# A change to a kernel

A Trainium2 kernel in raw Bass. Each change is traced through the code before it is run; then its result is given, and at the end why.

## The kernel

This version passes the check below. Parts that the changes do not touch are left out, as marked.

~~~python
import concourse.bass as bass
from concourse import mybir
from contextlib import ExitStack
import numpy as np
F32 = mybir.dt.float32
F16 = mybir.dt.float16
BF16 = mybir.dt.bfloat16
U8 = mybir.dt.uint8
ALU = mybir.AluOpType
ACT = mybir.ActivationFunctionType
T_ALL, D = 2048, 512
HB = D // 128
ST = 512
NST = T_ALL // ST
CH = 128
NCH = ST // CH
NH, DK, DV = 6, 64, 128
NPAIR = NH // 2
# ... lines 19 to 26 left out
IB = INTER // 128
SUB = 32
NSUB = CH // SUB
NINST = NSUB * NCH * NH
W_SCALE = 64.0
NCP = max(16, int(INTER * D / 128.9))
NCOL = INTER * D // 128
NCR = NCOL // 128
MID = 64
NW = 8
NF = 8 + NW
NP = IB // 2
# ... lines 39 to 42 left out
def spline_shapes():
# ... lines 44 to 46 left out
    first = i.reshape(NCOL, 128)[:, 0]
    knot = (i.reshape(NCOL, 128) == first[:, None]).sum(axis=1)
    step = (NCP - 1.0) / (n - 1)
# ... lines 50 to 56 left out
    runs = [(a, b, int(first[a])) for a, b in zip(cuts[:-1], cuts[1:])]
    later = (np.arange(128)[:, None] >= knot[None, :]).astype(np.uint8).view(np.uint32)
    consts = dict(frac=frac, later=later, powers=np.concatenate([hi, lo, hi]).astype(np.float32))
    consts.update(group_shapes(knot, start, powers, step))
    return runs, consts
def group_shapes(knot, start, powers, step):
    kn = knot.reshape(INTER, HB)
    member = np.argsort(-start.reshape(INTER, HB)[:, 0], kind="stable").reshape(IB, 128)
    basis = np.zeros((128, HB, IB, HB, NF))
    sample, turn = np.zeros((IB, HB, NW)), np.zeros((IB, HB))
    for g in range(IB):
        for b in range(HB):
            k = kn[member[g], b]
            if k.max() - k.min() <= NW:
                low, high = (0, k.min()), (k.min() + NW, 128)
                single = range(k.min(), min(k.min() + NW, 128))
# ... lines 73 to 75 left out
            assert len(single) <= NW
            basis[slice(*low), b, g, b, 0:4] = powers[:, slice(*low)].T
            basis[slice(*high), b, g, b, 4:8] = powers[:, slice(*high)].T
# ... lines 79 to 85 stand in the diff
                gknot=np.ascontiguousarray(kn[member].transpose(1, 0, 2)).astype(np.float32).reshape(128, IB * HB),
                member=np.ascontiguousarray(member.T).astype(np.uint32))
class At:
    def __init__(self, reg, off):
        self.reg, self.off = reg, off
    def val(self, per, n):
        assert self.first() or self.off * per + n > 0
        return self.off * per + n if self.reg is None else self.reg * per + (self.off * per + n)
    def idx(self):
        return self.off if self.reg is None else self.reg + self.off
    def first(self):
        return self.reg is None and self.off == 0
class Steps:
    def __init__(self, per):
        self.per, self.n = per, 0
    def start(self, at):
        assert self.n in (0, self.per), (self.n, self.per)
# ... lines 103 to 143 left out
class Preparation:
    def __init__(self, nc, A, scr, P, sb, sem, stage, spline, split):
        self.nc, self.A, self.scr, self.P = nc, A, scr, P
# ... lines 147 to 150 left out
        def part(width):
# ... lines 152 to 161 left out
        self.staged = [sem(f"staged{i}") for i in range(NSTG)]
        self.ab_in, self.small_in, self.hi_done, self.lo_done = sem("ab_in"), sem("small_in"), sem("hi_done"), sem("lo_done")
        self.const_made, self.padded, self.gathered = sem("const_made"), sem("padded"), sem("gathered")
        self.ctrl_in, self.sp_step, self.coef_out = sem("ctrl_in"), sem("sp_step"), sem("coef_out")
        self.nw_ready, self.nega_ready, self.coef_hi, self.coef_lo = (
            sem("nw_ready"), sem("nega_ready"), sem("coef_hi"), sem("coef_lo"))
        self.cleared = sem("cleared")
# ... lines 169 to 171 left out
    def parts(self, i):
        P = self.P
# ... lines 174 to 183 left out
    def load_piece(self, eng, i):
        if i >= NSTG:
            eng.wait_ge(self.lo_done, self.count(i - NSTG))
        if i < len(self.pieces):
            w, c0, _ = self.pieces[i]
            src = w.rearrange("(b p) n -> p b n", p=128)[:, :, c0:c0 + 384]
        else:
            h0 = 3 * (i - len(self.pieces))
            src = self.A.Wo.rearrange("(h p) n -> p h n", p=128)[:, h0:h0 + 3, :]
        eng.dma_start(self.parts(i)[0], src).then_inc(self.staged[i % NSTG], 16)
    def load_decay_weights(self, sp):
        sp.dma_start(self.ab_stage[:, :, 0:NH], self.A.Wa.rearrange("(b p) n -> p b n", p=128)).then_inc(self.ab_in, 16)
        sp.dma_start(self.ab_stage[:, :, NH:2 * NH], self.A.Wb.rearrange("(b p) n -> p b n", p=128)).then_inc(self.ab_in, 16)
    def load_small(self, sp):
        A, P, small_in = self.A, self.P, self.small_in
        sp.dma_start(P.dtb[:], A.dt_bias.partition_broadcast(128)).then_inc(small_in, 16)
        sp.dma_start(P.nega[:], A.A_log.partition_broadcast(128)).then_inc(small_in, 16)
# ... lines 201 to 203 left out
        sp.dma_start(P.taps[:, NQK:NBLK, :], A.cwv.rearrange("(b p) t -> p b t", p=128)).then_inc(small_in, 16)
        sp.dma_start(self.nw[:], A.nw.rearrange("(p a) -> p a", a=1)).then_inc(small_in, 16)
        sp.dma_start(self.frac[:, 0, :], A.frac).then_inc(small_in, 16)
    SMALL = 16 * (2 + 2 * NPAIR + 3)
    def pad_control_points(self, sp):
        A, scr, padded = self.A, self.scr, self.padded
# ... lines 210 to 215 left out
    def gather_control_points(self, sp):
        scr, runs = self.scr, self.A.runs
        sp.wait_ge(self.padded, 12 * 16)
        for c0, c1, j0 in runs:
            src = bass.AP(tensor=scr.pad.tensor, offset=scr.pad.offset + j0,
                          ap=[[NCP + 3, 3], [1, 5], [1, c1 - c0]])
            sp.dma_start(scr.ctrl[:, :, c0:c1], src, allow_slow_non_contiguous=c1 - c0 == 1).then_inc(self.gathered, 16)
# ... lines 223 to 225 left out
    def store_coefficients(self, sp):
        sp.wait_ge(self.coef_lo, 1)
        sp.dma_start(self.scr.rows.rearrange("(q i) n -> q (i n)", q=128), self.rows).then_inc(self.coef_out, 16)
        for a in range(2):
            for part in range(2):
                sp.dma_start(self.scr.coef[part, :, a, :].rearrange("k (q r) -> q k r", r=NCR),
                             self.dsp[:, part, 4 * a:4 * a + 4, :]).then_inc(self.coef_out, 16)
    COEF_OUT = 16 * (1 + 4)
    def decay_weights_high(self, act):
        act.wait_ge(self.ab_in, 32)
        self.nc.scalar.activation(self.P.wab_hi[:], self.ab_stage[:], ACT.Copy, scale=W_SCALE).then_inc(self.hi_done, 1)
    def piece_high(self, act, i):
        act.wait_ge(self.staged[i % NSTG], 16 * (i // NSTG + 1))
        src, hi, _ = self.parts(i)
        if i == len(self.pieces):
            act.wait_ge(self.small_in, self.SMALL)
            self.nc.scalar.activation(self.nw_s[:], self.nw[:], ACT.Copy, scale=W_SCALE).then_inc(self.nw_ready, 1)
            act.wait_ge(self.nw_ready, 1)
        scale = W_SCALE if i < len(self.pieces) else self.nw_s[:]
        self.nc.scalar.activation(hi, src, ACT.Copy, scale=scale).then_inc(self.hi_done, 1)
    def decay_rates(self, act):
        P = self.P
# ... lines 248 to 250 left out
        self.nc.scalar.activation(P.nega[:], P.nega[:], ACT.Copy, scale=-1.0).then_inc(self.nega_ready, 1)
    def decay_weights_low(self, dve):
        dve.wait_ge(self.hi_done, 3)
        self.nc.vector.scalar_tensor_tensor(out=self.P.wab_lo[:], in0=self.ab_stage[:], scalar=W_SCALE, in1=self.P.wab_hi[:],
                                            op0=ALU.mult, op1=ALU.subtract).then_inc(self.lo_done, 1)
    def piece_low(self, dve, i):
        dve.wait_ge(self.hi_done, self.count(i))
        src, hi, lo = self.parts(i)
        scale = W_SCALE if i < len(self.pieces) else self.nw_s[:]
        self.nc.vector.scalar_tensor_tensor(out=lo, in0=src, scalar=scale, in1=hi,
                                            op0=ALU.mult, op1=ALU.subtract).then_inc(self.lo_done, 1)
    def spline_coefficients(self, dve):
        nc, ctrl, co, t1, t2, dcf, dsp = self.nc, self.ctrl, self.co, self.t1, self.t2, self.dcf, self.dsp
        step = [0]
        def link(ins):
            step[0] += 1
            ins.then_inc(self.sp_step, 1)
            dve.wait_ge(self.sp_step, step[0])
# ... lines 269 to 279 left out
        link(stt(out=c3, in0=t1, scalar=1.5, in1=t2, op0=ALU.mult, op1=ALU.add))
        link(nc.vector.tensor_tensor(t2, p2, p0, ALU.subtract))
        link(nc.vector.tensor_scalar(c1, t2, 0.5, None, ALU.mult))
        link(stt(out=t1, in0=p1, scalar=-2.5, in1=p0, op0=ALU.mult, op1=ALU.add))
        link(stt(out=t1, in0=p2, scalar=2.0, in1=t1, op0=ALU.mult, op1=ALU.add))
        link(stt(out=c2, in0=p3, scalar=-0.5, in1=t1, op0=ALU.mult, op1=ALU.add))
        link(nc.vector.tensor_tensor(t1, c3, u, ALU.mult))
        link(stt(out=d2, in0=t1, scalar=3.0, in1=c2, op0=ALU.mult, op1=ALU.add))
# ... lines 288 to 297 left out
        nc.vector.tensor_scalar(hi, exact, W_SCALE, None, ALU.mult).then_inc(self.coef_hi, 1)
        dve.wait_ge(self.coef_hi, 1)
        stt(out=lo, in0=exact, scalar=W_SCALE, in1=hi, op0=ALU.mult, op1=ALU.subtract).then_inc(self.coef_lo, 1)
    def constants(self, pool):
        P, const_made = self.P, self.const_made
        n = [0]
        def made(ins):
# ... lines 305 to 309 left out
        made(g.affine_select(out=P.ident[:], in_=P.ident[:], compare_op=ALU.not_equal, fill=1.0, base=0,
                             pattern=[[-1, 128]], channel_multiplier=1))
        made(g.memset(P.ones[:], 1.0))
        made(g.affine_select(out=P.after[:], in_=P.ones[:], compare_op=ALU.is_gt, fill=0.0, base=0,
                             pattern=[[-1, 128]], channel_multiplier=1))
        made(g.affine_select(out=P.upto[:], in_=P.ones[:], compare_op=ALU.is_ge, fill=0.0, base=0,
                             pattern=[[1, 128]], channel_multiplier=-1))
# ... lines 317 to 328 left out
def attend(nc, A, scr, P, nst=NST):
    uses, per = bank_uses()
    with ExitStack() as ctx:
        def sb(name, shape, dt=F32):
            return ctx.enter_context(nc.sbuf_tensor(name, shape, dt))
        def sem(name):
            return ctx.enter_context(nc.semaphore(name))
# ... lines 336 to 382 left out
        x_in, ln_step, ln_stats, ln_rstd, xn_ready = sem("x_in"), sem("ln_step"), sem("ln_stats"), sem("ln_rstd"), sem("xn_ready")
# ... lines 384 to 672 left out
        def _(dve):
# ... lines 674 to 698 left out
            def xn_parts(s, tiles):
                for t in tiles:
                    ps, d = out_of(("ln", t))
                    dve.wait_ge(xhi_ready, s.val(NCH, t + 1))
                    cols = slice(CH * t, CH * t + CH)
                    v.tensor_tensor(x_lo[:, :, cols], ps[:].rearrange("p (b c) -> p b c", b=HB), x_hi[:, :, cols],
                                    ALU.subtract).then_inc(d, 1)
            def link(ins):
                n = steps.next()
                ins.then_inc(dve_step, 1)
                dve.wait_ge(dve_step, n)
# ... lines 710 to 725 left out
            def convolve(s, blocks):
                for i in range(TAPS):
                    for n in blocks:
# ... lines 729 to 732 left out
                        src = raw[:, n % 3, i:i + ST]
# ... lines 734 to 745 left out
            last = {}
# ... lines 747 to 781 left out
            def invert_blocks(s):
                t32.start(s)
                def step(ins):
# ... lines 785 to 793 left out
                half = SUB // 2
# ... lines 795 to 877 left out
            def gated(s, c):
                dve.wait_ge(rn_ready, s.val(NCH, c + 1))
                for h in range(NH):
                    o = O[:, c % 2, h, :]
                    ins = v.scalar_tensor_tensor(out=o, in0=o, scalar=rn[:, c % 2, h:h + 1],
                                                 in1=gate[:, c, DV * h:DV * h + DV], op0=ALU.mult, op1=ALU.mult)
                ins.then_inc(og_ready, 1)
# ... lines 885 to 982 left out
        def _(act):
            sc = nc.scalar
# ... lines 985 to 1040 left out
            def silu(s, n):
# ... lines 1042 to 1049 left out
                sc.activation(dst, cv[:, n % 2, :], ACT.Silu).then_inc(silu_done, 1)
            def decay_exps(s):
                ready(act, ("sums",), s)
                tot = sums[:, 2 * NCHH:3 * NCHH].rearrange("p (c b r) -> p c b r", c=NCH, r=2)
                sc.activation(gam[:], sums[:, 0:NCHH], ACT.Exp).then_inc(dec_ready, 1)
                sc.activation(suf[:], sums[:, NCHH:2 * NCHH], ACT.Exp).then_inc(dec_ready, 1)
                for r in range(2):
                    rows = slice(DK * r, DK * r + DK)
                    sc.activation(gC[rows, :, :], tot[rows, :, :, r], ACT.Exp).then_inc(dec_ready, 1)
            def pair_exps(s, c):
                if c:
                    ready(act, ("KQ", c - 1, len(KQ_HEADS) - 1), s)
                for hf in range(2):
# ... lines 1063 to 1065 left out
                    sc.activation(E[:, hf:NH:2, :], ps[:, 0:HALF].rearrange("p (h c) -> p h c", h=3), ACT.Exp).then_inc(d, 1)
            def local(s):
# ... lines 1068 to 1097 left out
                for c in range(NCH):
# ... lines 1099 to 1102 left out
                    sc.activation(X2s[:, c % 2, :, :], ps[:, 0:64 * NH].rearrange("p (h c) -> p h c", h=NH), ACT.Copy).then_inc(d, 1)
            def q_state(s, c):
                for hf in range(2):
# ... lines 1106 to 1108 left out
                    for h in range(hf, NH, 2):
                        ins = sc.activation(O[:, c % 2, h, :], ps[:, 128 * (h // 2):128 * (h // 2) + 128], ACT.Copy,
                                            scale=gam[:, ch(c, h):ch(c, h) + 1])
                    ins.then_inc(d, 1)
            def updates(s, c):
                for hf in range(2):
# ... lines 1115 to 1117 left out
                    sc.activation(U[:, hf:NH:2, :], ps[:, 0:HALF].rearrange("p (h d) -> p h d", h=3), ACT.Copy).then_inc(d, 1)
# ... lines 1119 to 1126 left out
            def og_high(s, c):
                for hf in range(2):
# ... lines 1129 to 1131 left out
                    sc.activation(og_hi[:, hf:NH:2, :], ps[:, 0:HALF].rearrange("p (h c) -> p h c", h=3),
                                  ACT.Copy).then_inc(oghi_ready, 1)
# ... lines 1134 to 1169 left out
        def _(pool):
            g_ = nc.gpsimd
            def ln_scale(s):
                pool.wait_ge(ln_stats, s.val(1, 1))
                g_.tensor_tensor(out=rstd[:], in0=mv[:, :, 1], in1=P.mhalf[:, 0:NCH], op=ALU.pow).then_inc(ln_rstd, 1)
# ... lines 1175 to 1179 left out
            def norm_scale(s, c):
                pool.wait_ge(t6_ready, s.val(NCH, c + 1))
                g_.tensor_tensor(out=rn[:, c % 2, :], in0=t6[:, c % 2, :], in1=P.mhalf[:, 0:NH], op=ALU.pow).then_inc(rn_ready, 1)
            def halo(s, n):
                ready(pool, ("blk", n), s)
                g_.tensor_tensor(out=raw[:, n % 3, 0:TAPS - 1], in0=P.halo[:, n, :], in1=P.zeros[:], op=ALU.add).then_inc(halo_used, 1)
                pool.wait_ge(halo_used, s.val(NBLK, n + 1))
                g_.tensor_tensor(out=P.halo[:, n, :], in0=raw[:, n % 3, ST:ST + TAPS - 1], in1=P.zeros[:], op=ALU.add).then_inc(raw_ready, 1)
            def add_taps(s, n):
# ... lines 1189 to 1191 left out
                g_.tensor_tensor(out=c, in0=c, in1=tp[:, 0, :], op=ALU.add).then_inc(tap_step, 1)
                g_.tensor_tensor(out=tp[:, 1, :], in0=tp[:, 1, :], in1=tp[:, 2, :], op=ALU.add).then_inc(tap_step, 1)
                pool.wait_ge(tap_step, s.val(2 * NV, 2 * i + 2))
                g_.tensor_tensor(out=c, in0=c, in1=tp[:, 1, :], op=ALU.add).then_inc(v_conv, 1)
            def square(s, n):
                pool.wait_ge(silu_done, s.val(NBLK, n + 1))
                src = kq[:, n % NPAIR, n // NPAIR, :]
                g_.tensor_tensor(out=square_of(n), in0=src, in1=src, op=ALU.mult).then_inc(sq_ready, 1)
            def masked_g(s, c):
                if c:
                    filled(pool, ("D", c - 1, 1), s)
                g_.tensor_tensor(out=gm[:], in0=P.upto[:].unsqueeze(1).broadcast_to([128, NH, CH]),
                                 in1=g[:, c, :].unsqueeze(2).broadcast_to([128, NH, CH]), op=ALU.mult).then_inc(gm_ready, 1)
# ... lines 1205 to 1240 left out
            g_.memset(W[:], 0.0).then_inc(prep.cleared, 1)
# ... lines 1242 to 1255 left out
        def _(sp):
            def load_x(s, b):
                if b is not None:
                    sp.wait_ge(v_conv, b.val(NV, NV))
                sp.dma_start(xb[:], x_v[s.idx()]).then_inc(x_in, 16)
# ... lines 1261 to 1309 left out
            with sp.Fori(0, nst - 1) as r:
# ... lines 1311 to 1317 left out
            store_first(At(None, nst - 1))
            store_y(At(None, nst - 1), NCH - 1)
            for i in range(2):
                sp.wait_ge(y_out[i], 16 * NCH // 2 * nst)
            sp.wait_ge(spilled, 32 * nst)
# ... lines 1323 to 1326 left out
def feed(nc, A, scr, nst=NST):
    with ExitStack() as ctx:
        def sb(name, shape, dt=F32):
            return ctx.enter_context(nc.sbuf_tensor(name, shape, dt))
        def sem(name):
# ... lines 1332 to 1347 stand in the diff
        used = 0
        def part(width):
            nonlocal used
            used += width
            return room[:, used - width:used]
        cg = part(IB * ROW)
        cf = part(2 * NG * NF).rearrange("p (m c f) -> p m c f", m=2, f=NF)
        early = part(2 * NG * NW).rearrange("p (m c e) -> p m c e", m=2, e=NW)
        tables = part(NG * (2 * NW + 1))
        gknot = part(NG)
        past = part(NG * NW // 4).bitcast(U8).rearrange("p (c e) -> p c e", e=NW)
        before = part(NG * NW // 4).bitcast(U8).rearrange("p (c e) -> p c e", e=NW)
        cubic = cg.rearrange("p (c m a k) -> p c m a k", m=3, a=2, k=4)
        sample, offset = (tables[:, NG * NW * i:NG * NW * (i + 1)].rearrange("p (c e) -> p c e", e=NW) for i in range(2))
        turn = tables[:, 2 * NG * NW:]
        sg = sb("sg", [128, 2, ST])
        hh = sb("hh", [128, 2, ST])
# ... lines 1365 to 1369 left out
        ident = sb("fident", [128, 128])
        pow_in = sb("pow_in", [12, 128])
        coef = dw[0:12].rearrange("p i a d -> p (i a d)").rearrange("p (a i c) -> p a i c", a=2, c=GC)
        powers = sb("powers", [12, 128], F16)
        pg = [ctx.enter_context(nc.psum_tensor(f"pg{i}", [128, 512], F32)) for i in range(2)]
# ... lines 1375 to 1381 stand in the diff
            sem("poly_made"), sem("first_copied"), sem("picked"), sem("w_hi_made"), sem("w_made"))
        down_stored, down_in = sem("down_stored"), sem("down_in")
# ... lines 1384 to 1390 stand in the diff
        powers_ready = sem("powers_ready")
        block = ctx.enter_context(nc.Block())
        y_v = scr.y.rearrange("(s t p) d -> s t p d", t=NCH, p=128)
        o_v = A.out.rearrange("(n p) d -> n p d", p=128)
# ... lines 1395 to 1414 stand in the diff
                cols, blocks = slice(NCOL // 4 * k, NCOL // 4 * (k + 1)), slice(IB // 4 * k, IB // 4 * (k + 1))
                for row, part in ((0, 0), (4, 0), (8, 1)):
                    sp.dma_start(coef[row:row + 4, :, blocks, :].rearrange("k a i c -> k a (i c)"),
                                 scr.coef[part, :, :, cols]).then_inc(coef_in[k], 16)
                words = slice(NCOL // 16 * k, NCOL // 16 * (k + 1))
                sp.dma_start(later_in[:, words], A.later[:, words]).then_inc(coef_in[k], 16)
            def load_x(s):
                if not s.first():
                    sp.wait_ge(feat_made, s.val(NP, 0))
                sp.dma_start(x_hi[:].rearrange("p b c -> p (b c)"), scr.xh[s.idx()]).then_inc(x_in, 16)
                sp.dma_start(x_lo[:].rearrange("p b c -> p (b c)"), scr.xl[s.idx()]).then_inc(x_in, 16)
# ... lines 1426 to 1434 left out
            for k in range(4):
                bs = slice(IB // 4 * k, IB // 4 * (k + 1))
# ... lines 1437 to 1444 left out
            for i in range(2):
                sp.wait_ge(y_out[i], 16 * NCH // 2 * nst)
        @block.gpsimd
        def _(pool):
            g_ = nc.gpsimd
            def load_y(s, t):
                if not (s.first() and t < 2):
                    pool.wait_ge(y_out[t % 2], s.val(16 * NCH // 2, 16 * (t // 2)))
                pool.dma_start(yr[:, t % 2, :], y_v[s.idx(), t]).then_inc(y_in[t % 2], 16)
            def gather(out, g, src, arrived):
                pool.indirect_dma_start(out, None, src, bass.IndirectOffsetOnAxis(ap=member[:, g:g + 1], axis=0)
                                        ).then_inc(arrived, 16)
            pool.wait_ge(member_in, 16)
            for g in range(IB):
                gather(cg[:, ROW * g:ROW * (g + 1)], g, scr.rows, cubics_in)
            g_.memset(ident[:], 0.0).then_inc(ident_made, 1)
            pool.wait_ge(ident_made, 1)
            g_.affine_select(out=ident[:], in_=ident[:], compare_op=ALU.not_equal, fill=1.0, base=0,
                             pattern=[[-1, 128]], channel_multiplier=1).then_inc(ident_made, 1)
            pool.wait_ge(tables_in, 32)
            pool.wait_ge(cubics_in, 16 * IB)
            step = 0
            def link(ins):
                nonlocal step
                step += 1
                ins.then_inc(early_step, 1)
# ... lines 1471 to 1477 stand in the diff
                gather(dw[:, g].rearrange("p a n -> p (a n)"), g, scr.down, down_in)
            for t in range(NCH):
                load_y(At(None, 0), t)
            with pool.Fori(0, nst - 2) as r:
                for t in range(NCH):
                    load_y(At(r, 1), t)
            for t in range(NCH):
                load_y(At(None, nst - 1), t)
        @block.tensor
        def _(pe):
            def polynomial(q):
# ... lines 1489 to 1492 left out
                for a, ps in enumerate((pg, pu)):
                    ins = nc.tensor.matmul(ps[q % 2][:], powers[:], coef[:, a, q, :], start=True, stop=True)
                ins.then_inc(poly_made, 1)
# ... lines 1496 to 1504 stand in the diff
                ins.then_inc(feat_made, 1)
# ... lines 1506 to 1516 stand in the diff
                if not (s.first() and i < 2):
# ... lines 1518 to 1528 stand in the diff
                ps, tok = pd[t % 2], slice(CH * t, CH * t + CH)
                for i in range(IB):
                    if t == 0 and i in (0, IB - 2, IB - 1):
                        pe.wait_ge(it_ready, s.val(IB, max(i + 1, IB - 2)))
                    nc.tensor.matmul(ps[:], it_hi[:, i, tok], dw[:, i, 0, :], start=i == 0, stop=False)
# ... lines 1534 to 1558 stand in the diff
            for n in range(TURNS):
# ... lines 1560 to 1577 stand in the diff
        def _(act):
# ... lines 1579 to 1588 stand in the diff
                    act.wait_ge(w_made, q - 1)
                sc.activation(wt[:, q % 2, :], pg[q % 2][:], ACT.Copy).then_inc(first_copied, 1)
            def weight_hi(q):
                act.wait_ge(picked, q + 1)
# ... lines 1593 to 1605 stand in the diff
                if not (s.first() and i < 2):
                    act.wait_ge(h_ready, s.val(IB, i - 1))
                sc.activation(sg[:, i % 2, :], pg[i % 2][:], ACT.Silu, scale=1.0 / W_SCALE).then_inc(sg_ready, 1)
# ... lines 1609 to 1623 stand in the diff
                if 1 <= q <= IB:
                    weight_hi(q - 1)
            s0 = At(None, 0)
            for k in range(NP):
                make(2 * k)
                make(2 * k + 1)
                if k >= 1:
                    feature_hi(s0, k - 1)
            make(IB)
# ... lines 1633 to 1644 stand in the diff
            def pick(q):
                dve.wait_ge(first_copied, q + 1)
                if q % 4 == 0:
                    dve.wait_ge(coef_in[q // 4], 64)
                v.copy_predicated(wt[:, q % 2, :], later[:, q, :], pu[q % 2][:]).then_inc(picked, 1)
            def weight_lo(q):
# ... lines 1651 to 1683 stand in the diff
                dve.wait_ge(up_made, s.val(IB, i + 1))
                if not (s.first() and i < 2):
                    dve.wait_ge(it_ready, s.val(IB, i - 1))
                v.tensor_tensor(hh[:, i % 2, :], sg[:, i % 2, :], pu[i % 2][:], ALU.mult).then_inc(h_ready, 1)
            def inter_lo(s, i):
                dve.wait_ge(hi_ready, s.val(IB, i + 1))
                v.tensor_tensor(it_lo[:, i, :], hh[:, i % 2, :], it_hi[:, i, :], ALU.subtract).then_inc(it_ready, 1)
            def finish(s, t):
                dve.wait_ge(down_made, s.val(NCH, t + 1))
# ... lines 1693 to 1707 stand in the diff
            def make(q):
                if q < IB:
                    pick(q)
# ... lines 1711 to 1713 left out
            dve.wait_ge(const_in, 16)
            v.tensor_copy(powers[:], pow_in[:]).then_inc(powers_ready, 1)
            for k in range(NP):
                make(2 * k)
# ... lines 1718 to 1736 stand in the diff
        self.x = aps["x"].rearrange("a t d -> (a t) d")
        self.out = out.rearrange("a t d -> (a t) d")
        self.Wq, self.Wk, self.Wv, self.Wg, self.Wo = (aps[n] for n in ("Wq", "Wk", "Wv", "Wg", "Wo"))
# ... lines 1740 to 1743 left out
        self.basis_hi, self.basis_lo, self.tables, self.gknot, self.member = (
            aps[n] for n in ("basis_hi", "basis_lo", "tables", "gknot", "member"))
        self.runs = runs
class Scratch:
    def __init__(self, dram):
        self.pad, self.ctrl = dram("pad", [3, NCP + 3]), dram("ctrl_cols", [3, 5, NCOL])
        self.rows = dram("coef_rows", [INTER, ROW])
        self.coef = dram("coef_down", [2, 4, 2, NCOL], F16)
        self.down = dram("down_rows", [INTER, 2 * D], F16)
        self.y = dram("y_attn", [T_ALL, D])
        self.xh, self.xl = dram("xn_hi", [NST, 128, HB * ST], F16), dram("xn_lo", [NST, 128, HB * ST], F16)
        self.b, self.t, self.tt = (dram(n, [NSUB, NCH * NH, SUB, SUB]) for n in ("b_blocks", "t_blocks", "tt_blocks"))
class Persistent:
    def __init__(self, sb):
        self.w_hi, self.w_lo = sb("w_hi", [128, HB, WCOLS], F16), sb("w_lo", [128, HB, WCOLS], F16)
# ... lines 1759 to 1761 left out
        self.ident, self.ones, self.after, self.upto, self.level32 = (
            sb(n, [128, 128]) for n in ("ident", "ones", "after", "upto", "level32"))
# ... lines 1764 to 1767 left out
def build(nc, A, nst=NST):
# ... lines 1769 to 1771 left out
    with ExitStack() as ctx:
        def sb(name, shape, dt=F32):
            return ctx.enter_context(nc.sbuf_tensor(name, shape, dt))
        P = Persistent(sb)
# ... lines 1776 to 1794 left out
~~~

## The check

Each version is built for the chip and then run in the instruction-level simulator with its race detector on. The run must end, and the outputs must be finite and agree with the reference within bounds. A version can fail by a data race, a semaphore race, a deadlock, NaN or inf, wrong values, a read of memory that it has not written, or a refusal by the build. The simulator fills memory that was never written with NaN and refuses most reads of bytes that still belong to an earlier tile.

## Change 1, to the kernel above

~~~diff
--- before.py
+++ after.py
@@ -79,7 +79,7 @@
             for e, j in enumerate(single):
                 basis[j, b, g, b, 8 + e], sample[g, b, e] = 1.0, j
             turn[g, b] = high[0]
-    basis = basis.reshape(128, HB * IB * HB * NF) * W_SCALE
+    basis = basis.reshape(128, HB, NP, 128).transpose(0, 2, 1, 3).reshape(128, NP * HB * 128) * W_SCALE
     hi = basis.astype(np.float16)
     tables = np.concatenate([sample.ravel(), ((sample - MID) * step).ravel(), turn.ravel()])
     return dict(basis_hi=hi, basis_lo=(basis - hi).astype(np.float16), tables=tables.astype(np.float32),
@@ -1332,16 +1332,15 @@
             return ctx.enter_context(nc.semaphore(name))
         GC = NCOL // IB
         NG = IB * HB
-        b_hi = sb("b_hi", [128, HB, NP, 128], F16)
-        b_lo = sb("b_lo", [128, HB, NP, 128], F16)
-        c_hi = sb("c_hi", [128, 2, NP, 128], F16)
-        c_lo = sb("c_lo", [128, 2, NP, 128], F16)
+        b_hi = sb("b_hi", [128, NP, HB, 128], F16)
+        b_lo = sb("b_lo", [128, NP, HB, 128], F16)
+        c_hi = sb("c_hi", [128, 2, IB, 128], F16)
+        c_lo = sb("c_lo", [128, 2, IB, 128], F16)
         dn = sb("dn", [128, IB, 2, D], F16)
         dw = sb("dw", [128, IB, 2, D], F16)
         x_hi = sb("fx_hi", [128, HB, ST], F16)
         x_lo = sb("fx_lo", [128, HB, ST], F16)
-        f_hi = sb("f_hi", [128, NP, ST], F16)
-        f_lo = sb("f_lo", [128, NP, ST], F16)
+        f = sb("f", [128, IB, ST], F16)
         it = sb("it", [128, 2, IB, ST], F16)
         it_hi, it_lo = it[:, 0], it[:, 1]
         room = it[:].rearrange("p a i c -> p (a i c)").bitcast(F32)
@@ -1375,7 +1374,8 @@
         pu = [ctx.enter_context(nc.psum_tensor(f"pu{i}", [128, 512], F32)) for i in range(2)]
         pf = [ctx.enter_context(nc.psum_tensor(f"pf{i}", [128, 512], F32)) for i in range(2)]
         pd = [ctx.enter_context(nc.psum_tensor(f"pd{i}", [128, 512], F32)) for i in range(2)]
-        const_in, basis_in, member_in, tables_in = sem("const_in"), sem("basis_in"), sem("member_in"), sem("tables_in")
+        const_in, member_in, tables_in = sem("const_in"), sem("member_in"), sem("tables_in")
+        basis_in = [sem(f"basis_in{k}") for k in range(4)]
         x_in, y_in, y_out = sem("fx_in"), [sem(f"y_in{i}") for i in range(2)], [sem(f"out{i}") for i in range(2)]
         coef_in = [sem(f"coef_in{k}") for k in range(4)]
         poly_made, first_copied, picked, w_hi_made, w_made = (
@@ -1384,7 +1384,7 @@
         cubics_in, early_step, single_step, turned_made, ident_made = (
             sem("cubics_in"), sem("early_step"), sem("single_step"), sem("turned_made"), sem("ident_made"))
         turned_hi, turned_lo = sem("turned_hi"), sem("turned_lo")
-        feat_made, feat_hi, feat_ready = sem("feat_made"), sem("feat_hi"), sem("feat_ready")
+        feat_made, feat_hi, feat_lo, feat_ready = sem("feat_made"), sem("feat_hi"), sem("feat_lo"), sem("feat_ready")
         gate_made, up_made, sg_ready, h_ready, hi_ready, it_ready = (
             sem("gate_made"), sem("up_made"), sem("sg_ready"), sem("h_ready"), sem("hi_ready"), sem("it_ready"))
         down_made, down_read = sem("down_made"), sem("down_read")
@@ -1395,20 +1395,17 @@
         HORNER = 6
         EARLY_STEPS = 2 * (1 + HORNER)
         SINGLE_STEPS = 2 + 2 * (3 + HORNER)
-        TURNS = 2 * NP // 4
+        TURNS = 2 * IB // 4
+        LOW, HIGH = slice(0, 64), slice(64, 128)
         PN = GC // IB
         def down_block(part, i):
             return dn[:, :, part, PN * i:PN * i + PN]
         def by_block(t):
             return t.rearrange("p (o b) -> p b o", b=IB)
-        def at_samples(out, m, a, ops, link):
-            c = [cubic[:, :, m, a, k:k + 1].broadcast_to([128, NG, NW]) for k in range(4)]
-            link(ops.tensor_tensor(out, offset, c[3], ALU.mult))
-            link(ops.tensor_tensor(out, out, c[2], ALU.add))
-            link(ops.tensor_tensor(out, out, offset, ALU.mult))
-            link(ops.tensor_tensor(out, out, c[1], ALU.add))
-            link(ops.tensor_tensor(out, out, offset, ALU.mult))
-            link(ops.tensor_tensor(out, out, c[0], ALU.add))
+        def at_samples(out, m, a, ops, k, link):
+            c = [cubic[:, :, m, a, n:n + 1].broadcast_to([128, NG, NW]) for n in range(4)]
+            link(ops.tensor_tensor(out, c[3] if k == 0 else out, offset, ALU.mult))
+            link(ops.tensor_tensor(out, out, c[2 - k], ALU.add))
         @block.sync
         def _(sp):
             def load_coef(k):
@@ -1471,7 +1468,8 @@
                 pool.wait_ge(early_step, step)
             for m in range(2):
                 link(g_.tensor_copy(cf[:, m, :, 0:4], cubic[:, :, m, 0, :]))
-                at_samples(early[:, m], m, 0, g_, link)
+                for k in range(3):
+                    at_samples(early[:, m], m, 0, g_, k, link)
             assert step == EARLY_STEPS
             pool.wait_ge(down_stored, 4 * 16)
             for g in range(IB):
@@ -1496,9 +1494,11 @@
             def features(s, k):
                 if not (s.first() and k < 2):
                     pe.wait_ge(feat_ready, s.val(NP, k - 1))
+                if s.first() and k % 2 == 0:
+                    pe.wait_ge(basis_in[k // 2], 32)
                 ps = pf[k % 2]
                 for hb in range(HB):
-                    f_h, f_l = b_hi[:, hb, k, :], b_lo[:, hb, k, :]
+                    f_h, f_l = b_hi[:, k, hb, :], b_lo[:, k, hb, :]
                     nc.tensor.matmul(ps[:], f_h, x_hi[:, hb, :], start=hb == 0, stop=False)
                     nc.tensor.matmul(ps[:], f_h, x_lo[:, hb, :], start=False, stop=False)
                     ins = nc.tensor.matmul(ps[:], f_l, x_hi[:, hb, :], start=False, stop=hb == HB - 1)
@@ -1506,11 +1506,11 @@
             def turn_coefficients(n):
                 if n >= 2:
                     pe.wait_ge(turned_lo, n - 1)
-                m, k0 = n // 2, 4 * (n % 2)
-                flat = cf[:, m].rearrange("p c f -> p (c f)")
+                m, g0 = n // 4, 4 * (n % 4)
                 for k in range(4):
-                    ins = nc.tensor.transpose(pd[n % 2][:, 128 * k:128 * k + 128],
-                                              flat[:, 128 * (k0 + k):128 * (k0 + k + 1)], ident[:])
+                    group = cf[:, m, HB * (g0 + k):HB * (g0 + k + 1), :].rearrange("p c f -> p (c f)")
+                    for half in (LOW, HIGH):
+                        ins = nc.tensor.transpose(pd[n % 2][LOW, 128 * k:128 * k + 128], group, ident[:])
                 ins.then_inc(turned_made, 1)
             def gate_up(s, i, m):
                 ps, made, read = ((pg[i % 2], gate_made, sg_ready), (pu[i % 2], up_made, h_ready))[m]
@@ -1518,11 +1518,8 @@
                     pe.wait_ge(read, s.val(IB, i - 1))
                 if m == 0 and i % 2 == 0:
                     pe.wait_ge(feat_ready, s.val(NP, i // 2 + 1))
-                half, k = slice(64 * (i % 2), 64 * (i % 2) + 64), i // 2
-                c_h, c_l = c_hi[half, m, k, :], c_lo[half, m, k, :]
-                nc.tensor.matmul(ps[:], c_h, f_hi[half, k, :], start=True, stop=False)
-                nc.tensor.matmul(ps[:], c_h, f_lo[half, k, :], start=False, stop=False)
-                nc.tensor.matmul(ps[:], c_l, f_hi[half, k, :], start=False, stop=True).then_inc(made, 1)
+                nc.tensor.matmul(ps[:], c_hi[:, m, i, :], f[:, i, :], start=True, stop=False)
+                nc.tensor.matmul(ps[:], c_lo[:, m, i, :], f[:, i, :], start=False, stop=True).then_inc(made, 1)
             def down(s, t):
                 if not (s.first() and t < 2):
                     pe.wait_ge(down_read, s.val(NCH, t - 1))
@@ -1534,25 +1531,25 @@
                     nc.tensor.matmul(ps[:], it_hi[:, i, tok], dw[:, i, 1, :], start=False, stop=False)
                     ins = nc.tensor.matmul(ps[:], it_lo[:, i, tok], dw[:, i, 0, :], start=False, stop=i == IB - 1)
                 ins.then_inc(down_made, 1)
-            def all_features(s):
-                pe.wait_ge(x_in, s.val(32, 32))
+            def groups(s, following):
+                if following is not None:
+                    pe.wait_ge(x_in, following.val(32, 32))
                 for k in range(NP):
-                    features(s, k)
-            def gates_ups(s):
-                for i in range(IB):
-                    gate_up(s, i, 0)
-                    gate_up(s, i, 1)
+                    for i in (2 * k, 2 * k + 1):
+                        gate_up(s, i, 0)
+                        gate_up(s, i, 1)
+                    if following is not None:
+                        features(following, k)
             s0 = At(None, 0)
             pe.wait_ge(powers_ready, 1)
-            for q in range(2):
+            for q in range(4):
                 polynomial(q)
             pe.wait_ge(x_in, 32)
-            pe.wait_ge(basis_in, 32)
             for k in range(NP):
-                for q in (2 * k + 2, 2 * k + 3):
+                features(s0, k)
+                for q in (2 * k + 4, 2 * k + 5):
                     if q < IB:
                         polynomial(q)
-                features(s0, k)
             pe.wait_ge(ident_made, 2)
             pe.wait_ge(early_step, EARLY_STEPS)
             pe.wait_ge(single_step, SINGLE_STEPS)
@@ -1560,18 +1557,16 @@
                 turn_coefficients(n)
             pe.wait_ge(picked, IB)
             pe.wait_ge(turned_lo, TURNS)
-            gates_ups(s0)
-            all_features(At(None, 1))
+            groups(s0, At(None, 1))
             pe.wait_ge(down_in, 16 * IB)
             for t in range(NCH):
                 down(s0, t)
             with pe.Fori(0, nst - 2) as r:
-                gates_ups(At(r, 1))
-                all_features(At(r, 2))
+                groups(At(r, 1), At(r, 2))
                 for t in range(NCH):
                     down(At(r, 1), t)
             last = At(None, nst - 1)
-            gates_ups(last)
+            groups(last, None)
             for t in range(NCH):
                 down(last, t)
         @block.scalar
@@ -1579,10 +1574,14 @@
             sc = nc.scalar
             act.dma_start(member[:], A.member).then_inc(member_in, 16)
             act.dma_start(pow_in[:], A.powers).then_inc(const_in, 16)
-            act.dma_start(b_hi[:].rearrange("p b k f -> p (b k f)"), A.basis_hi).then_inc(basis_in, 16)
-            act.dma_start(b_lo[:].rearrange("p b k f -> p (b k f)"), A.basis_lo).then_inc(basis_in, 16)
-            act.dma_start(tables, A.tables.partition_broadcast(128)).then_inc(tables_in, 16)
-            act.dma_start(gknot, A.gknot).then_inc(tables_in, 16)
+            for k in range(4):
+                cols = slice(2 * HB * 128 * k, 2 * HB * 128 * (k + 1))
+                for functions, src in ((b_hi, A.basis_hi), (b_lo, A.basis_lo)):
+                    act.dma_start(functions[:, 2 * k:2 * k + 2].rearrange("p k b f -> p (k b f)"), src[:, cols]
+                                  ).then_inc(basis_in[k], 16)
+                if k == 1:
+                    act.dma_start(tables, A.tables.partition_broadcast(128)).then_inc(tables_in, 16)
+                    act.dma_start(gknot, A.gknot).then_inc(tables_in, 16)
             def first_cubic(q):
                 act.wait_ge(poly_made, q + 1)
                 if q >= 2:
@@ -1593,13 +1592,14 @@
                 sc.activation(down_block(0, q), by_block(wt[:, q % 2, :]), ACT.Copy).then_inc(w_hi_made, 1)
             def feature_hi(s, k):
                 act.wait_ge(feat_made, s.val(NP, k + 1))
-                if k == 0 and not s.first():
-                    act.wait_ge(up_made, s.val(IB, 0))
-                sc.activation(f_hi[:, k, :], pf[k % 2][:], ACT.Copy, scale=1.0 / W_SCALE).then_inc(feat_hi, 1)
+                if not s.first():
+                    act.wait_ge(up_made, s.val(IB, 2 * k + 2 - IB))
+                sc.activation(f[LOW, 2 * k, :], pf[k % 2][LOW, :], ACT.Copy, scale=1.0 / W_SCALE).then_inc(feat_hi, 1)
+                sc.activation(f[HIGH, 2 * k + 1, :], pf[k % 2][HIGH, :], ACT.Copy, scale=1.0 / W_SCALE).then_inc(feat_hi, 1)
             def turned_high(n):
                 act.wait_ge(turned_made, n + 1)
-                m, k0 = n // 2, 4 * (n % 2)
-                sc.activation(c_hi[:, m, k0:k0 + 4, :].rearrange("p k r -> p (k r)"), pd[n % 2][:], ACT.Copy,
+                m, g0 = n // 4, 4 * (n % 4)
+                sc.activation(c_hi[:, m, g0:g0 + 4, :].rearrange("p g r -> p (g r)"), pd[n % 2][:], ACT.Copy,
                               scale=W_SCALE).then_inc(turned_hi, 1)
             def gated(s, i):
                 act.wait_ge(gate_made, s.val(IB, i + 1))
@@ -1609,15 +1609,17 @@
             def inter_hi(s, i):
                 act.wait_ge(h_ready, s.val(IB, i + 1))
                 sc.activation(it_hi[:, i, :], hh[:, i % 2, :], ACT.Copy).then_inc(hi_ready, 1)
-            def hidden(s):
-                for i in range(IB):
-                    gated(s, i)
-                    if i >= 1:
-                        inter_hi(s, i - 1)
+            def groups(s, following):
+                for k in range(NP):
+                    for i in (2 * k, 2 * k + 1):
+                        gated(s, i)
+                        if i >= 1:
+                            inter_hi(s, i - 1)
+                    if following is not None and k >= 1:
+                        feature_hi(following, k - 1)
                 inter_hi(s, IB - 1)
-            def features_high(s):
-                for k in range(NP):
-                    feature_hi(s, k)
+                if following is not None:
+                    feature_hi(following, NP - 1)
             def make(q):
                 if q < IB:
                     first_cubic(q)
@@ -1633,12 +1635,10 @@
             feature_hi(s0, NP - 1)
             for n in range(TURNS):
                 turned_high(n)
-            hidden(s0)
-            features_high(At(None, 1))
+            groups(s0, At(None, 1))
             with act.Fori(0, nst - 2) as r:
-                hidden(At(r, 1))
-                features_high(At(r, 2))
-            hidden(At(None, nst - 1))
+                groups(At(r, 1), At(r, 2))
+            groups(At(None, nst - 1), None)
         @block.vector
         def _(dve):
             v = nc.vector
@@ -1651,33 +1651,33 @@
                 dve.wait_ge(w_hi_made, q + 1)
                 v.tensor_tensor(down_block(1, q), by_block(wt[:, q % 2, :]), down_block(0, q), ALU.subtract).then_inc(w_made, 1)
             def feature_lo(s, k):
-                dve.wait_ge(feat_hi, s.val(NP, k + 1))
-                v.scalar_tensor_tensor(out=f_lo[:, k, :], in0=pf[k % 2][:], scalar=1.0 / W_SCALE, in1=f_hi[:, k, :],
-                                       op0=ALU.mult, op1=ALU.subtract).then_inc(feat_ready, 1)
-            def single_samples():
-                step = 0
-                def link(ins):
-                    nonlocal step
-                    step += 1
-                    ins.then_inc(single_step, 1)
-                    dve.wait_ge(single_step, step)
+                dve.wait_ge(feat_hi, s.val(2 * NP, 2 * k + 2))
+                v.scalar_tensor_tensor(out=f[HIGH, 2 * k, :], in0=pf[k % 2][LOW, :], scalar=1.0 / W_SCALE,
+                                       in1=f[LOW, 2 * k, :], op0=ALU.mult, op1=ALU.subtract).then_inc(feat_lo, 1)
+                v.scalar_tensor_tensor(out=f[LOW, 2 * k + 1, :], in0=pf[k % 2][HIGH, :], scalar=1.0 / W_SCALE,
+                                       in1=f[HIGH, 2 * k + 1, :], op0=ALU.mult, op1=ALU.subtract).then_inc(feat_ready, 1)
+            step = 0
+            def link(ins):
+                nonlocal step
+                step += 1
+                ins.then_inc(single_step, 1)
+                dve.wait_ge(single_step, step)
+            def sample_masks():
                 dve.wait_ge(tables_in, 32)
-                dve.wait_ge(cubics_in, 16 * IB)
                 wide = gknot.unsqueeze(2).broadcast_to([128, NG, NW])
                 link(v.tensor_tensor(before, wide, sample, ALU.is_gt))
                 link(v.tensor_tensor(past, wide, turn.unsqueeze(2).broadcast_to([128, NG, NW]), ALU.is_gt))
-                for m in range(2):
-                    at_samples(cf[:, m, :, 8:NF], m, 1, v, link)
-                    link(v.tensor_copy(cf[:, m, :, 4:8], cubic[:, :, m, 1, :]))
-                    link(v.copy_predicated(cf[:, m, :, 4:8], past[:, :, 0:4], cubic[:, :, m, 0, :]))
-                    dve.wait_ge(early_step, (1 + HORNER) * (m + 1))
-                    link(v.copy_predicated(cf[:, m, :, 8:NF], before, early[:, m]))
-                assert step == SINGLE_STEPS
+            def next_cubic(m):
+                link(v.tensor_copy(cf[:, m, :, 4:8], cubic[:, :, m, 1, :]))
+                link(v.copy_predicated(cf[:, m, :, 4:8], past[:, :, 0:4], cubic[:, :, m, 0, :]))
+            def first_samples(m):
+                dve.wait_ge(early_step, (1 + HORNER) * (m + 1))
+                link(v.copy_predicated(cf[:, m, :, 8:NF], before, early[:, m]))
             def turned_low(n):
                 dve.wait_ge(turned_hi, n + 1)
-                m, k0 = n // 2, 4 * (n % 2)
-                v.scalar_tensor_tensor(out=c_lo[:, m, k0:k0 + 4, :].rearrange("p k r -> p (k r)"), in0=pd[n % 2][:],
-                                       scalar=W_SCALE, in1=c_hi[:, m, k0:k0 + 4, :].rearrange("p k r -> p (k r)"),
+                m, g0 = n // 4, 4 * (n % 4)
+                v.scalar_tensor_tensor(out=c_lo[:, m, g0:g0 + 4, :].rearrange("p g r -> p (g r)"), in0=pd[n % 2][:],
+                                       scalar=W_SCALE, in1=c_hi[:, m, g0:g0 + 4, :].rearrange("p g r -> p (g r)"),
                                        op0=ALU.mult, op1=ALU.subtract).then_inc(turned_lo, 1)
             def product(s, i):
                 dve.wait_ge(sg_ready, s.val(IB, i + 1))
@@ -1693,15 +1693,17 @@
                 dve.wait_ge(y_in[t % 2], s.val(16 * NCH // 2, 16 * (t // 2 + 1)))
                 v.scalar_tensor_tensor(out=yr[:, t % 2, :], in0=pd[t % 2][:], scalar=W_SCALE ** -2, in1=yr[:, t % 2, :],
                                        op0=ALU.mult, op1=ALU.add).then_inc(down_read, 1)
-            def hidden(s):
-                for i in range(IB):
-                    product(s, i)
-                    if i >= 1:
-                        inter_lo(s, i - 1)
+            def groups(s, following):
+                for k in range(NP):
+                    for i in (2 * k, 2 * k + 1):
+                        product(s, i)
+                        if i >= 1:
+                            inter_lo(s, i - 1)
+                    if following is not None and k >= 1:
+                        feature_lo(following, k - 1)
                 inter_lo(s, IB - 1)
-            def features_low(s):
-                for k in range(NP):
-                    feature_lo(s, k)
+                if following is not None:
+                    feature_lo(following, NP - 1)
             def finish_all(s):
                 for t in range(NCH):
                     finish(s, t)
@@ -1718,19 +1720,26 @@
                 make(2 * k + 1)
                 if k >= 1:
                     feature_lo(s0, k - 1)
+                if k == 1:
+                    sample_masks()
+                    dve.wait_ge(cubics_in, 16 * IB)
+                if k >= 2:
+                    m = (k - 2) // 3
+                    at_samples(cf[:, m, :, 8:NF], m, 1, v, (k - 2) % 3, link)
             make(IB)
             feature_lo(s0, NP - 1)
-            single_samples()
+            for m in range(2):
+                next_cubic(m)
+                first_samples(m)
+            assert step == SINGLE_STEPS
             for n in range(TURNS):
                 turned_low(n)
-            hidden(s0)
-            features_low(At(None, 1))
+            groups(s0, At(None, 1))
             finish_all(s0)
             with dve.Fori(0, nst - 2) as r:
-                hidden(At(r, 1))
-                features_low(At(r, 2))
+                groups(At(r, 1), At(r, 2))
                 finish_all(At(r, 1))
-            hidden(At(None, nst - 1))
+            groups(At(None, nst - 1), None)
             finish_all(At(None, nst - 1))
 class Arrays:
     def __init__(self, aps, out, runs):
~~~

### Trace

1. The diff in order.
 - `group_shapes`: the basis columns go from (b, k, f) to (k, b, f).
 - Buffers: `b_hi`/`b_lo` become [128, NP, HB, 128], `c_hi`/`c_lo` become [128, 2, IB, 128], and `f` [128, IB, ST] replaces `f_hi`/`f_lo`.
 - Semaphores: `basis_in` becomes four, and `feat_lo` is new.
 - `TURNS` doubles, and `LOW`/`HIGH` are added. `at_samples` is cut into three parts.
 - PE: `features`, `turn_coefficients` and `gate_up` are reworked, `groups` interleaves the next step's features, and polynomials run four ahead.
 - ACT: the basis DMAs are in four pieces, and `feature_hi`, `turned_high` and `groups` are changed.
 - DVE: `feature_lo`, the sample steps, `turned_low` and `groups` are changed.

2. Sizes. Four `basis_in` pieces of two k each give NP = 8 and IB = 16. `NF` = 16, so HB*NF = 64. The basis has HB*IB*HB*NF = 4*1024 columns, equal to 4*8*128, and the transpose yields 8*4*128. Each DMA piece covers 2*4*128 = 1024 columns, matching `functions[:, 2*k:2*k+2]`. The layout agrees.

3. Space. `c_hi` and `c_lo` grow from 4 to 8 KiB each per partition. `f` takes 16 KiB, as `f_hi` and `f_lo` together did. Growth is 8 KiB, and some allocations are left out, so no total can be formed.

4. Basis arrival. Each `basis_in[k]` receives two DMAs, 32 in all. `features(s0, k)` waits for 32 on `basis_in[k // 2]` at k = 0, 2, 4, 6. The piece for k = 2, 3 is piece 1, which is right. Waiting for the full sum of both DMAs is sound.

5. `at_samples`. k = 0 gives c3*offset + c2, k = 1 gives out*offset + c1, and k = 2 adds c0. Pool counts 2*(1 + 6) = 14 = `EARLY_STEPS`. DVE counts 2 for the masks, 12 for the samples at k = 2..7 with m = 0,0,0,1,1,1, and 2*3 for the copies. The sum is 20 = 2 + 2*9 = `SINGLE_STEPS`. The `cubics_in` wait comes at k = 1, before k = 2. Each step is linked.

6. Could the prologue block? PE issues polynomials 0..3, then features 0, polynomials 4 and 5, features 1, 6 and 7, then features 2. Features 2 waits `feat_ready` >= 1, set by `feature_lo(s0, 0)` after DVE's picks 2 and 3, whose polynomials are already issued. At k = 7, `feat_ready` >= 6 needs `feature_lo(5)`, placed after pick 13, while polynomials up to 15 are already issued. Nothing circular appears in the printed lines; the waits inside `polynomial` are left out.

7. Steady loop. `feature_hi(following, k)` waits `up_made` at `s.val(16, 2k + 2 - 16)`. For following = 1 and k = 0 that is 2, so gate and up for i = 0, 1 of step 0 are done reading `f[:, 0]` and `f[:, 1]`. For k = 7 it is 16. DVE's writes follow through `feat_hi` at 2*8*s + 2k + 2, matching two increments per feature. PE at features k = 2 of step 1 waits for 8 + 1 = 9, reached by `feature_lo(following, 0)` in DVE's trip k = 1, after product 3, whose matmuls precede. No cycle. `x_in` for step 1 needs 64, and the load's own wait is `feat_made` >= 8. This closes.

8. `feature_lo` operands. The first instruction reads `pf` partitions 0-63 and `f` partitions 0-63 and writes 64-127. The second is the mirror. Each has one PSUM input and one SBUF input, so the one-PSUM-input limit in the Trainium skill's "PSUM — Partial Sum Buffer" holds, and the pair is not two SBUF inputs in different quadrants. ACT and DVE do not meet in a `pf` bank, since DVE waits `feat_hi` and PE waits `feat_ready`.

9. `gate_up` now contracts all 128 rows. For even i, `f` holds the high part in LOW and the low part in HIGH; for odd i the halves are swapped. With coefficients repeated in both halves, c_hi*(f_hi + f_lo) + c_lo*(f_hi + f_lo) results. So rows 64-127 of `c_hi` must carry a copy of the 64 coefficients.

10. Who writes those rows? `group` is cf[:, m, 4 blocks, :], [128, 64], so its transpose is [64, 128]. The loop is `for half in (LOW, HIGH):`, but the output is `pd[n % 2][LOW, 128 * k:128 * k + 128]`. The name `half` is never used. For n = 0, k = 0, both trips write partitions 0-63, columns 0-127. For k = 3, both write partitions 0-63, columns 384-511. The middle turn n = 3 and last turn n = 7 write partitions 0-63 of `pd[1]` again. No trip writes partitions 64-127.

11. Could something else have filled them? `pd` is otherwise written by `down`, which on every path comes after the turns and after `groups(s0, ...)`. Polynomials go to `pg`/`pu` and features to `pf`. So at the first turn, partitions 64-127 of `pd[0]` have no writer under this tensor. Physically the bank may hold what `attend` left there.

12. The reader. `turned_high(0)` takes `pd[n % 2][:]`, all 128 partitions by 512 columns, into `c_hi[:, m, g0:g0 + 4, :]`. `turned_low` reads the same range. Its wait `turned_made` >= 1 is met, so the access happens. The upper half is unwritten, or belongs to an earlier tensor. Had it been let through, the upper rows would enter every gate and up sum as NaN or as foreign values.

13. Weighing. The bounds, counts and waits of the regrouped loops close. The certain fault is the read of partitions 64-127 of `pd` in `turned_high(0)`, on every schedule, before any output of the second phase. The simulator either refuses that read or returns NaN or leftovers. The first symptom is forecast as a read of unwritten or foreign bytes, with wrong values or NaN as the alternative if leftovers pass unnoticed.

Verdict before the run: it reads memory that it has not written, or goes out of bounds (chance of passing: 2 in 100).

### Result

The version read memory that it had not written, or went out of bounds.

~~~text
RuntimeError: Attempt to read data for psum tensor pd0 (id: 15) accessed memory that's potentially conflicting with
  - bank6 (line 380, 
~~~

## Why change 1 failed

Another version passed the same check. Against the failing version (the hunks that bear on the fault; 2 others are left out):

~~~diff
--- before.py
+++ after.py
@@ -1395,8 +1395,13 @@
         HORNER = 6
         EARLY_STEPS = 2 * (1 + HORNER)
         SINGLE_STEPS = 2 + 2 * (3 + HORNER)
-        TURNS = 2 * IB // 4
+        TURNS = 2 * NP // 4
         LOW, HIGH = slice(0, 64), slice(64, 128)
+        COPIES = [(e, half) for e, own in enumerate((LOW, HIGH)) for half in (own, HIGH if e == 0 else LOW)]
+        def turned(part, n, e, half):
+            m, k0 = n % 2, 4 * (n // 2)
+            return (part[half, m, 2 * k0 + e:2 * k0 + 8:2, :],
+                    pd[n % 2][(LOW, HIGH)[e], :].rearrange("p (k r) -> p k r", r=128))
         PN = GC // IB
         def down_block(part, i):
             return dn[:, :, part, PN * i:PN * i + PN]
@@ -1505,17 +1510,20 @@
                 ins.then_inc(feat_made, 1)
             def turn_coefficients(n):
                 if n >= 2:
-                    pe.wait_ge(turned_lo, n - 1)
-                m, g0 = n // 4, 4 * (n % 4)
+                    pe.wait_ge(turned_lo, 4 * (n - 1))
+                m, k0 = n % 2, 4 * (n // 2)
+                flat = cf[:, m].rearrange("p c f -> p (c f)")
                 for k in range(4):
-                    group = cf[:, m, HB * (g0 + k):HB * (g0 + k + 1), :].rearrange("p c f -> p (c f)")
-                    for half in (LOW, HIGH):
-                        ins = nc.tensor.transpose(pd[n % 2][LOW, 128 * k:128 * k + 128], group, ident[:])
+                    ins = nc.tensor.transpose(pd[n % 2][:, 128 * k:128 * k + 128],
+                                              flat[:, 128 * (k0 + k):128 * (k0 + k + 1)], ident[:])
                 ins.then_inc(turned_made, 1)
             def gate_up(s, i, m):
                 ps, made, read = ((pg[i % 2], gate_made, sg_ready), (pu[i % 2], up_made, h_ready))[m]
                 if not (s.first() and i < 2):
                     pe.wait_ge(read, s.val(IB, i - 1))
+                if s.first() and i % 8 == 0 and m == 0:
+                    pe.wait_ge(turned_hi, 8 * (i // 8 + 1))
+                    pe.wait_ge(turned_lo, 8 * (i // 8 + 1))
                 if m == 0 and i % 2 == 0:
                     pe.wait_ge(feat_ready, s.val(NP, i // 2 + 1))
                 nc.tensor.matmul(ps[:], c_hi[:, m, i, :], f[:, i, :], start=True, stop=False)
@@ -1598,9 +1605,9 @@
                 sc.activation(f[HIGH, 2 * k + 1, :], pf[k % 2][HIGH, :], ACT.Copy, scale=1.0 / W_SCALE).then_inc(feat_hi, 1)
             def turned_high(n):
                 act.wait_ge(turned_made, n + 1)
-                m, g0 = n // 4, 4 * (n % 4)
-                sc.activation(c_hi[:, m, g0:g0 + 4, :].rearrange("p g r -> p (g r)"), pd[n % 2][:], ACT.Copy,
-                              scale=W_SCALE).then_inc(turned_hi, 1)
+                for e, half in COPIES:
+                    out, src = turned(c_hi, n, e, half)
+                    sc.activation(out, src, ACT.Copy, scale=W_SCALE).then_inc(turned_hi, 1)
             def gated(s, i):
                 act.wait_ge(gate_made, s.val(IB, i + 1))
                 if not (s.first() and i < 2):
@@ -1674,11 +1682,12 @@
                 dve.wait_ge(early_step, (1 + HORNER) * (m + 1))
                 link(v.copy_predicated(cf[:, m, :, 8:NF], before, early[:, m]))
             def turned_low(n):
-                dve.wait_ge(turned_hi, n + 1)
-                m, g0 = n // 4, 4 * (n % 4)
-                v.scalar_tensor_tensor(out=c_lo[:, m, g0:g0 + 4, :].rearrange("p g r -> p (g r)"), in0=pd[n % 2][:],
-                                       scalar=W_SCALE, in1=c_hi[:, m, g0:g0 + 4, :].rearrange("p g r -> p (g r)"),
-                                       op0=ALU.mult, op1=ALU.subtract).then_inc(turned_lo, 1)
+                for e, half in COPIES:
+                    own = COPIES[2 * e][1]
+                    out, src = turned(c_lo, n, e, half)
+                    dve.wait_ge(turned_hi, 4 * n + 2 * e + 2)
+                    v.scalar_tensor_tensor(out=out, in0=src, scalar=W_SCALE, in1=turned(c_hi, n, e, own)[0],
+                                           op0=ALU.mult, op1=ALU.subtract).then_inc(turned_lo, 1)
             def product(s, i):
                 dve.wait_ge(sg_ready, s.val(IB, i + 1))
                 dve.wait_ge(up_made, s.val(IB, i + 1))
~~~

The rule comes from the message: a read of `pd0` touched bytes still belonging to the earlier tensor `bank6`. `turn_coefficients` loops `for half in (LOW, HIGH):` but writes `pd[n % 2][LOW, 128 * k:128 * k + 128]` on both trips, so `half` is unused. `group` has 4*16 = 64 columns, so each transpose fills only partitions 0-63.

After `turned_made` reaches 1, `turned_high(0)` reads `pd[n % 2][:]`, all 128 partitions. Partitions 64-127 were never written under `pd0`. The message names the tensor but not the reading instruction. That read is the likely one, since `turned_low(0)` waits for `turned_hi`.

The repair transposes 128 columns of `flat` at a time into `pd[n % 2][:, 128 * k:128 * k + 128]`, two groups together, filling all partitions. `turned` and `COPIES` then take each 64-partition half and copy it into both halves of `c_hi` and `c_lo`, in `turned_high` and `turned_low`. This cures the fault: every byte read has been written, and the upper coefficient rows get real values.

A chip would be harmed too (not run). The Trainium skill's "PSUM — Partial Sum Buffer" says nothing resets PSUM data within a process. Leftovers would therefore enter rows 64-127 of `c_hi` and `c_lo`, which `gate_up` contracts over all 128 rows.

The trace in hindsight. The forecast was right, and for the real cause. Steps 10 to 12 decided it: the unused `half`, partitions 64-127 of `pd` without a writer, and the full read in `turned_high(0)`. The recounts hold: 14 early steps, 2 + 12 + 6 = 20 single steps, eight turns, 8 KiB growth, and waits of 2, 16, 9 and 64. Step 3 could form no total and step 6 rested partly on left-out waits in `polynomial`. Step 2 took NP = 8 and IB = 16 from slicing, as INTER is not printed. The message settles what step 11 left open: the bank was still held by an earlier tensor, `bank6`, and the read was refused. The passing version does not have this fault.

To carry over. When a transpose or matmul output is narrowed to fewer partitions, or is meant to be duplicated in two partition halves, check that the loop variable reaches the output slice and that the writes cover every partition the evacuating copy reads.
